# A change to a kernel

A Trainium2 kernel in Tile for eight cores. Each change is traced through the code before it is run; then its result is given, and at the end why.

## The inputs

From the reference program:

~~~python
kernel_name = 'mk_seq_postln_d1_jaxref_r8_fe4c9a'
~~~

The reference program's inputs, by name, type and shape, before any split over the cores:

~~~text
L0_attn_X: bfloat16 [32, 256, 128]
L0_attn_Wq: bfloat16 [2, 8, 128, 16]
L0_attn_Wk: bfloat16 [2, 8, 128, 16]
L0_attn_Wv: bfloat16 [2, 8, 128, 16]
L0_attn_W_G: bfloat16 [2, 128, 128]
L0_attn_W_O: bfloat16 [2, 128, 128]
L0_attn_gn_w: bfloat16 [2, 128]
L0_attn_gn_b: bfloat16 [2, 128]
L0_attn_ln1_w: bfloat16 [2, 128]
L0_attn_ln1_b: bfloat16 [2, 128]
L0_attn_ln2_w: bfloat16 [2, 128]
L0_attn_ln2_b: bfloat16 [2, 128]
L0_attn_ffn_w1: bfloat16 [2, 128, 512]
L0_attn_ffn_b1: bfloat16 [2, 512]
L0_attn_ffn_w2: bfloat16 [2, 512, 128]
L0_attn_ffn_b2: bfloat16 [2, 128]
L0_ffn_ln_g: bfloat16 [128]
L0_ffn_ln_b: bfloat16 [128]
L0_ffn_wq: bfloat16 [128, 128]
L0_ffn_wk: bfloat16 [128, 128]
L0_ffn_wv: bfloat16 [128, 128]
L0_ffn_wo: bfloat16 [128, 128]
L0_ffn_gate_w: bfloat16 [8, 128]
L0_ffn_w1: bfloat16 [8, 128, 512]
L0_ffn_b1: bfloat16 [8, 512]
L0_ffn_w2: bfloat16 [8, 512, 128]
L0_ffn_b2: bfloat16 [8, 128]
~~~

## The kernel

This version passes the check below. Parts that the changes do not touch are left out, as marked.

~~~python
import numpy as np
import ml_dtypes
import concourse.bass as bass
from concourse import mybir
F32 = mybir.dt.float32
BF16 = mybir.dt.bfloat16
I32 = mybir.dt.int32
OP = mybir.AluOpType
AF = mybir.ActivationFunctionType
X = mybir.AxisListType.X
EPS = 1e-5
RET_BIAS = 15.0
MOE_BIAS = 0.0
D = 128
L = 256
HEADS = 8
HD = 16
def input_shard_spec():
    c8 = ("core_a", "core_b", "hbm")
    c4 = ("core_b", "hbm")
    return {
        "L0_attn_X": (c8, None, None),
        "L0_ffn_w1": (c4, None, None),
        "L0_ffn_b1": (c4, None),
        "L0_ffn_w2": (c4, None, None),
        "L0_ffn_b2": (c4, None),
    }
def _tables():
    half = HD // 2
    pos = np.arange(L, dtype=np.float64)
    base = (np.arange(0, HD, 2, dtype=np.float64) + 0.4 * HD) / (1.4 * HD)
    sc = base[None, :] ** (pos / 512.0)[:, None]
    inv = 1.0 / 10000.0 ** (np.arange(half, dtype=np.float64) / half)
    ang = pos[:, None] * inv[None, :]
    gam = (1.0 - np.exp(np.linspace(np.log(1 / 32), np.log(1 / 64), HEADS))).astype(np.float32)
    lg = np.log(gam.astype(np.float64))
    sgn = np.tile(np.array([-1.0, 1.0]), half)
    dup = lambda t: np.repeat(t, 2, axis=-1)
    out = []
    for s, g in ((sc, 1.0), (1.0 / sc, -1.0)):
        c = dup(np.cos(ang) * s)
        n = dup(np.sin(ang) * s) * sgn[None, :]
        dec = np.exp(g * lg[:, None] * (pos - 128.0)[None, :])
        for t in (c, n):
            full = dec[:, :, None] * t[None, :, :]
            out.append(full.transpose(0, 2, 1).reshape(D, L))
    return np.stack(out, axis=1)
def _constants():
    tab = _tables()
    p = np.arange(128)
    ident = np.eye(128)
    caus = (p[None, :] >= p[:, None]).astype(np.float64)
    blk = (p[None, :] // HD == p[:, None] // HD).astype(np.float64)
    perm = np.zeros((128, 2, 2, 128))
    for c in range(2):
        for q in range(128):
            perm[q, c, q % 2, 64 * c + q // 2] = 1.0
    bf = np.concatenate(
        [ident, tab.reshape(128, -1), caus, blk, perm.reshape(128, -1)], axis=1
    ).astype(ml_dtypes.bfloat16)
    m2 = np.stack([(p // HD) % 2 == 0, (p // HD) % 2 == 1], axis=1)
    m8 = np.stack([(p // 4) % 8 == j for j in range(8)], axis=1)
    f = np.concatenate([m2, m8], axis=1).astype(np.float32)
    return bf, f
PE, ACT, DVE, POOL = "pe", "act", "dve", "pool"
class Buf:
    def __init__(self, tag=None):
        self.tag, self.tile, self.first, self.last = tag, None, None, None
        self.writers, self.readers = [], []
class Op:
    def __init__(self, alts, prio, table, avail, name):
        self.alts, self.bias, self.table, self.avail, self.name = alts, prio, table, avail, name
        self.deps, self.succ, self.alloc, self.free = set(), [], [], []
        self.start = self.end = self.eng = None
        self.cp = None
class Plan:
    SLOTS = {"A": 2, "B": 4, "pt": 6}
    SWITCH = 1.283
    EPS = 0.15
    def __init__(self):
        self.ops = []
    def op(self, eng, dur, fn, r=(), w=(), prio=0.0, table=None, avail=0.0, after=(), name=""):
        alts = [(eng, dur, fn)] if isinstance(eng, str) else [(e, d, fn) for e, d in eng]
        o = Op(alts, prio, table, avail, name)
        for b in r:
            o.deps.update(b.writers)
        for b in w:
            o.deps.update(b.writers)
            o.deps.update(b.readers)
        o.deps.update(after)
        o.deps.discard(None)
        for b in list(r) + list(w):
            if b.tag:
                if b.first is None:
                    b.first = o
                b.last = o
        for b in r:
            b.readers.append(o)
        for b in w:
            b.writers.append(o)
        for b in set(list(r) + list(w)):
            if b.tag:
                self.bufs = getattr(self, "bufs", [])
                if b not in self.bufs:
                    self.bufs.append(b)
        self.ops.append(o)
        return o
    @staticmethod
    def lat(a, b):
        if a == PE:
            return 0.03 if b == PE else 0.25
        if b == PE:
            return 0.2
        if a == b:
            return 0.03 if a == ACT else 0.125
        return 0.15
    def schedule(self):
        for b in self.bufs:
            b.first.alloc.append(b)
            b.last.free.append(b)
        for o in self.ops:
            for d in o.deps:
                d.succ.append(o)
        for o in reversed(self.ops):
            d = min(x[1] for x in o.alts)
            o.cp = d + max((x.cp + self.lat(o.alts[0][0], x.alts[0][0]) for x in o.succ), default=0.0)
        free = {k: [0.0] * n for k, n in self.SLOTS.items()}
        clock = {PE: 0.0, ACT: 0.0, DVE: 0.0, POOL: 0.0}
        table = None
        need = {o: len(o.deps) for o in self.ops}
        ready = [o for o in self.ops if not o.deps]
        order = []
        while ready:
            cands = []
            for o in ready:
                t = o.avail
                ok = True
                cnt = {}
                for b in o.alloc:
                    cnt[b.tag] = cnt.get(b.tag, 0) + 1
                for k, n in cnt.items():
                    if len(free[k]) < n:
                        ok = False
                    else:
                        t = max(t, sorted(free[k])[n - 1])
                if not ok:
                    continue
                best = None
                for e, d, fn in o.alts:
                    r = t
                    for p in o.deps:
                        r = max(r, p.end + self.lat(p.eng, e))
                    st = max(r, clock[e])
                    sw = e == ACT and o.table is not None and table is not None and table not in o.table
                    if best is None or st + d < best[0] + best[2] - 1e-9:
                        best = (st, e, d, fn, sw)
                cands.append((best, o))
            if not cands:
                raise RuntimeError("plan deadlock")
            eff = lambda c: c[0][0] + (self.SWITCH if c[0][4] else 0.0)
            lo = min(cands, key=lambda c: eff(c))
            e = lo[0][1]
            lim = eff(lo) + self.EPS
            pool = [c for c in cands if c[0][1] == e and (eff(c) <= lim or (c[0][4] and c[0][0] <= lim and c[1].cp + c[1].bias > lo[1].cp + lo[1].bias))]
            (st, e, d, fn, sw), o = max(pool, key=lambda c: c[1].cp + c[1].bias)
            if sw:
                st += self.SWITCH
            if e == ACT and o.table is not None and (table is None or table not in o.table):
                table = o.table[0]
            o.start, o.end, o.eng, o.fn = st, st + d, e, fn
            clock[e] = o.end
            for b in o.alloc:
                free[b.tag].sort()
                free[b.tag].pop(0)
            for b in o.free:
                free[b.tag].append(o.end + 0.25)
            ready.remove(o)
            order.append(o)
            for x in o.succ:
                need[x] -= 1
                if need[x] == 0:
                    ready.append(x)
        assert len(order) == len(self.ops)
        order.sort(key=lambda o: o.start)
        return order
def kernel(tc, ins, outs):
    nc = tc.nc
    V, S, P, T = nc.vector, nc.scalar, nc.gpsimd, nc.tensor
    cb_np, cf_np = _constants()
    cb_d = nc.inline_tensor(cb_np, name="kconst_bf")
    cf_d = nc.inline_tensor(cf_np, name="kconst_f32")
    groups = [[0], [1], [2], [3]]
# ... lines 193 to 199 left out
    ):
        x0 = cp.tile([128, 8, 128], BF16, name="x0")
        xd = ins["L0_attn_X"][:, :, :].rearrange("b (t p) d -> p (b t) d", p=128)
        cb = cp.tile([128, cb_np.shape[1]], BF16, name="cb")
        cf = cp.tile([128, cf_np.shape[1]], F32, name="cf")
        ident = cb[:, 0:128]
        tabs = [cb[:, 128 + 256 * i : 384 + 256 * i] for i in range(4)]
        caus = cb[:, 1152:1280]
        blk = cb[:, 1280:1408]
        perm = cb[:, 1408:1920].rearrange("p (c t q) -> p c t q", c=2, t=2)
        m2 = cf[:, 0:2]
        m8 = cf[:, 2:10]
        def load(name, src, shape, dt=BF16, eng=None):
            t = cp.tile(shape, dt, name=name)
            (eng or nc.sync).dma_start(out=t[:], in_=src)
            return t
        def loadx(g, eng):
            a, b = g[0] * 2, g[-1] * 2 + 2
            eng.dma_start(out=x0[:, a:b, :], in_=xd[:, a:b, :])
        hw = {n: cp.tile([128, 2, 128], BF16, name=n) for n in ("Wq", "Wk", "Wv")}
        def loadw(n, l, eng):
            eng.dma_start(
                out=hw[n][:, l, :].rearrange("d (h e) -> d h e", h=HEADS),
                in_=ins["L0_attn_" + n][l, :, :, :].rearrange("h d e -> d h e"),
            )
        vs = cp.tile([30, 128], BF16, name="vs")
        loadx(groups[0], nc.sync)
        nc.scalar.dma_start(out=cb[:, 0:128], in_=cb_d[:, 0:128])
        nc.scalar.dma_start(out=vs[0:2, :], in_=ins["L0_attn_ln1_w"][:, :])
        nc.scalar.dma_start(out=vs[2:4, :], in_=ins["L0_attn_ln1_b"][:, :])
# ... lines 230 to 233 left out
        nc.sync.dma_start(out=vs[8:10, :], in_=ins["L0_attn_ln2_w"][:, :])
        nc.sync.dma_start(out=vs[10:12, :], in_=ins["L0_attn_ln2_b"][:, :])
        nc.scalar.dma_start(out=vs[12:20, :], in_=ins["L0_attn_ffn_b1"][:, :].rearrange("l (k p) -> (l k) p", p=128))
        nc.sync.dma_start(out=vs[20:28, :], in_=ins["L0_ffn_b1"][:, :].rearrange("l (k p) -> (l k) p", p=128))
        nc.sync.dma_start(out=vs[28:29, :], in_=ins["L0_ffn_ln_g"][:].unsqueeze(0))
        nc.sync.dma_start(out=vs[29:30, :], in_=ins["L0_ffn_ln_b"][:].unsqueeze(0))
        nc.scalar.dma_start(out=cb[:, 128:1920], in_=cb_d[:, 128:1920])
        loadw("Wv", 0, nc.sync)
        WG = load("WG", ins["L0_attn_W_G"][:, :, :].rearrange("l d e -> d l e"), [128, 2, 128], eng=nc.scalar)
        nc.sync.dma_start(out=cf[:], in_=cf_d[:, :])
        WO = load("WO", ins["L0_attn_W_O"][:, :, :].rearrange("l d e -> d l e"), [128, 2, 128])
        for g in groups[1:]:
            loadx(g, nc.sync)
# ... lines 247 to 255 left out
        vf = cp.tile([128, 30], F32, name="vf")
# ... lines 257 to 261 left out
        OPA = plan.op
        E = {ACT: S, DVE: V, POOL: P}
        hs = {n: cp.tile([128, 2, 128], BF16, name=n + "s") for n in ("Wq", "Wk")}
        WvC = cp.tile([128, 2, 128], BF16, name="WvC")
        vm = cp.tile([128, 16], F32, name="vm")
        WOh = cp.tile([128, 2, 128], BF16, name="WOh")
        WOb = cp.tile([128, 2, 128], BF16, name="WOb")
        zero = cp.tile([128, 128], BF16, name="zero")
        W = {(n, l): Buf() for n in ("q", "k", "v", "o") for l in range(2)}
        def prep(l):
            pr = 0.0 if l == 0 else -12.0
            av = 6.0 if l == 0 else 14.0
            for n, key in (("Wq", "q"), ("Wk", "k")):
                src = hw[n][:, l, :].rearrange("d (a two) -> d a two", two=2)
                dst = hs[n][:, l, :].rearrange("d (a two) -> d a two", two=2)
                for i in range(2):
                    OPA([(DVE, 0.13), (POOL, 0.18)] if l == 0 else POOL, 0.18,
                        lambda e, dst=dst, src=src, i=i: E[e].tensor_copy(out=dst[:, :, i], in_=src[:, :, 1 - i]),
                        w=[W[key, l]], prio=pr, avail=av)
# ... lines 281 to 283 left out
            OPA(DVE, 0.2, lambda e: V.scalar_tensor_tensor(
                out=WvC[:, l, :].rearrange("d (h e) -> d h e", h=8),
                in0=vm[:, 8 * l : 8 * l + 8].unsqueeze(2).to_broadcast([128, 8, 16]),
                scalar=-1.0 / HD, in1=w3, op0=OP.mult, op1=OP.add,
            ), w=[W["v", l]], prio=pr, avail=av + 1)
            OPA(POOL, 0.26, lambda e: P.tensor_scalar(out=WOh[:, l, :], in0=WO[:, l, :], scalar1=0.5, scalar2=1.0, op0=OP.mult, op1=OP.mult), w=[W["o", l]], prio=pr, avail=10.0)
            OPA(POOL, 0.34, lambda e: P.tensor_scalar(out=WOb[:, l, :], in0=WO[:, l, :], scalar1=gnb[l], scalar2=0.5, op0=OP.mult, op1=OP.mult), w=[W["o", l]], prio=pr, avail=10.0)
        wqh = cp.tile([128, 128], BF16, name="wqh")
        vaug = [kp.tile([128, 2 * len(g), 32, 5], BF16, name=f"vaug{gi}") for gi, g in enumerate(groups)]
        B2 = Buf()
        def prep2():
            OPA(POOL, 0.26, lambda e: P.tensor_scalar(out=wqh[:], in0=fw["wq"][:], scalar1=0.5, scalar2=1.0, op0=OP.mult, op1=OP.mult), w=[B2], prio=-15.0, avail=14.0)
            OPA(POOL, 0.2, lambda e: P.memset(zero[:], 0.0), w=[B2], prio=-15.0)
            for gi in range(len(groups)):
                OPA(POOL, 0.25, lambda e, gi=gi: P.memset(vaug[gi][:, :, :, 4], 1.0), w=[B2], prio=-15.0)
        class Ctx:
            def __init__(self, bt):
                self.gi = bt
                self.a = 2 * bt
                self.ne = DVE if bt in DVE_NEWTON else POOL
            def t(self, tag, shape, dt=BF16, bufs=None):
                kw = {} if bufs is None else {"bufs": bufs}
                return wp.tile(shape, dt, tag=f"{tag}{self.gi}", name=f"{tag}{self.gi}", **kw)
        DVE_NEWTON = (0, 2)
        N, NT = 256, 2
        EXPT = ("exp",)
        GELT = ("gelu",)
        TANT = ("gelu", "exp")
        PS = {
            "A": lambda: pa.tile([128, 2, 512], F32, tag="A", name="psA"),
            "B": lambda: pb.tile([128, 512], F32, tag="B", name="psB"),
            "pt": lambda: ep.tile([128, 2, 512], BF16, tag="pt", name="pt"),
        }
        def tl(b):
            if b.tile is None:
                b.tile = PS[b.tag]()
            return b.tile
        class SB(Buf):
            def __init__(self, c, tag, shape, dt=BF16, bufs=None):
                super().__init__()
                self.mk = lambda: c.t(tag, shape, dt, bufs)
        def sb(b):
            if b.tile is None:
                b.tile = b.mk()
            return b.tile
        VF = Buf()
        pvs = Buf("B")
        OPA(PE, 0.1, lambda e: T.transpose(tl(pvs)[:].bitcast(BF16)[:, 0:30], vs[:, :], ident[0:30, 0:30]), w=[pvs], avail=5.0, prio=50)
        OPA(DVE, 0.1, lambda e: V.tensor_copy(out=vf[:], in_=tl(pvs)[:].bitcast(BF16)[:, 0:30]), r=[pvs], w=[VF], prio=50)
        def newton(c, y, ve, h, n, e, pr):
            G = V if e == DVE else P
# ... lines 335 to 346 left out
                    def st1(_, a=a, cur=cur):
                        for k in range(n):
                            yk = f(cur)[:, k : k + 1]
                            G.tensor_scalar(out=f(a)[:, k : k + 1], in0=yk, scalar1=f(h)[:, k : k + 1], scalar2=yk, op0=OP.mult, op1=OP.mult)
# ... lines 351 to 360 left out
        def rsqrt(c, v, vap, n, tag, pr, eps=EPS, scale=1.0, e=None):
            e = e or c.ne
            G = V if e == DVE else P
            tiny = 0.075 if e == DVE else 0.155
            ve, h, y = SB(c, "rs_ve", [128, 64], F32), SB(c, "rs_h", [128, 64], F32), SB(c, tag, [128, 64], F32)
            OPA(e, tiny, lambda _: G.tensor_scalar(out=sb(ve)[:, 0:n], in0=vap(), scalar1=scale, scalar2=eps, op0=OP.mult, op1=OP.add), r=[v], w=[ve], prio=pr)
            OPA(e, tiny, lambda _: G.tensor_scalar(out=sb(h)[:, 0:n], in0=vap(), scalar1=-0.5 * scale, scalar2=-0.5 * eps, op0=OP.mult, op1=OP.add), r=[v], w=[h], prio=pr)
            newton(c, y, ve, h, n, e, pr)
            return y
        def ln_stats(c, src, sap, pr):
            st, mv = SB(c, "bst", [128, NT, 6], F32), SB(c, "bmv", [128, NT, 2], F32)
            for t in range(NT):
                OPA(DVE, 0.2, lambda _, t=t: V.bn_stats(out=sb(st)[:, t, :], in_=sap()[:, t, :]), r=[src], w=[st] if t == 0 else [st], prio=pr)
            def agg(_):
                for t in range(NT):
                    V.bn_aggr(out=sb(mv)[:, t, :], in_=sb(st)[:, t, :])
            OPA(DVE, 0.15, agg, r=[st], w=[mv], prio=pr)
            return mv
        def ln_norm(c, src, sap, mv, r, rap, tag, pr, d):
            dst = SB(c, tag, [128, NT, 128])
            def go(_):
                for t in range(NT):
                    V.tensor_scalar(
                        out=sb(dst)[:, t, :], in0=sap()[:, t, :], scalar1=sb(mv)[:, t, 0:1], scalar2=rap(t),
                        op0=OP.subtract, op1=OP.mult,
                    )
            OPA(DVE, d * NT, go, r=[src, mv, r], w=[dst], prio=pr)
            return dst
        def transp(src, pr, tag="B"):
            ps = Buf("B")
            def go(_):
                v = tl(ps)[:].bitcast(BF16)
                for t in range(NT):
                    T.transpose(v[:, t * 128 : t * 128 + 128], sb(src)[:, t, :], ident)
            OPA(PE, 0.22, go, r=[src], w=[ps], prio=pr)
            return ps, lambda: tl(ps)[:].bitcast(BF16)[:, 0:N]
        def affine_T(c, xn, w, b, tag, pr):
            ps, ap = transp(xn, pr)
            hT = SB(c, tag, [128, N])
            def go(e):
                if e == DVE:
                    V.tensor_scalar(out=sb(hT)[:], in0=ap(), scalar1=w, scalar2=b, op0=OP.mult, op1=OP.add)
                else:
                    S.activation(sb(hT)[:], ap(), AF.Identity, bias=b, scale=w)
            OPA([(DVE, 0.32), (ACT, 0.45)], 0, go, r=[ps, VF], w=[hT], prio=pr)
            return hT
        def layernorm_T(c, src, sap, w, b, tag, pr, stat=None, stat_ap=None):
            mv = ln_stats(c, stat or src, stat_ap or sap, pr)
            r = rsqrt(c, mv, lambda: sb(mv)[:, :, 1], NT, "lnr", pr)
            xn = ln_norm(c, src, sap, mv, r, lambda t: sb(r)[:, t : t + 1], "xn", pr, 0.223)
            return affine_T(c, xn, w, b, tag, pr)
        def evac(dst, dap, src, sap, pr, n=N):
            def go(e):
                if e == ACT:
                    S.activation(dap(), sap(), AF.Copy)
                else:
                    V.tensor_copy(out=dap(), in_=sap())
            OPA([(ACT, 0.05 + n * 0.000833), (DVE, 0.068 + n / 960.0)], 0, go, r=[src], w=[dst], prio=pr)
        def ffn(c, hT, w1, bias, w2, b2t, resid, pr, permute=False):
            gts, hs_ = [], []
            for k0 in (0, 2):
                ps = Buf("B")
                def mm(_, ps=ps, k0=k0):
                    for k in range(2):
                        T.matmul(tl(ps)[:, k * N : k * N + N], lhsT=w1[:, (k0 + k) * 128 : (k0 + k) * 128 + 128], rhs=sb(hT)[:], start=True, stop=True, skip_group_check=True)
# ... lines 426 to 434 left out
            def second(half):
                for t in range(NT):
                    for k in range(2):
                        g = sb(gts[half])[:, k, :]
                        w = g.rearrange("p (q two) -> p two q", two=2)[:, t, :] if permute else g[:, t * 128 : t * 128 + 128]
                        T.matmul(o3()[:, t, :], lhsT=w, rhs=w2[:, 2 * half + k, :], start=False, stop=(half == 1 and k == 1), skip_group_check=True)
            def go0(_):
                T.matmul(o3(), lhsT=ident, rhs=b2t.unsqueeze(1).to_broadcast([128, NT, 128]), start=True, stop=False, skip_group_check=True)
                for _b, rap in resid:
                    rr = rap()
                    if permute:
                        for t in range(NT):
                            for ch in range(2):
                                T.matmul(o3()[:, t, :], lhsT=perm[:, ch, t, :], rhs=rr[:, ch, :], start=False, stop=False, skip_group_check=True)
                    else:
                        T.matmul(o3(), lhsT=ident, rhs=rr, start=False, stop=False, skip_group_check=True)
                second(0)
            OPA(PE, 0.22 + len(resid) * (0.44 if permute else 0.22) + 0.44, go0, r=[gts[0]] + [b for b, _ in resid], w=[o], prio=pr, after=[hs_[1]])
            OPA(PE, 0.44, lambda _: second(1), r=[gts[1]], w=[o], prio=pr)
            return o, o3
        def retention(c, l, xin, xap, pr, stat=None, stat_ap=None):
            hT = layernorm_T(c, xin, xap, l1w[l], l1b[l], "hT", pr, stat, stat_ap)
            qk = []
            for i, (n, key) in enumerate((("Wk", "k"), ("Wq", "q"))):
                q = SB(c, "rot" + n, [128, N])
                tb = cb[:, 640 - 512 * i : 1152 - 512 * i]
                ps = Buf("B")
                def mm(_, ps=ps, n=n):
                    T.matmul(tl(ps)[:, 0:N], lhsT=hw[n][:, l, :], rhs=sb(hT)[:], start=True, stop=True, skip_group_check=True)
                    T.matmul(tl(ps)[:, N : 2 * N], lhsT=hs[n][:, l, :], rhs=sb(hT)[:], start=True, stop=True, skip_group_check=True)
                OPA(PE, 0.44, mm, r=[hT, W[key, l]], w=[ps], prio=pr)
                ab = SB(c, "rotAB", [128, 512], bufs=2)
                OPA(DVE, 0.6, lambda _, ps=ps, ab=ab, tb=tb: V.tensor_tensor(out=sb(ab)[:], in0=tl(ps)[:], in1=tb, op=OP.mult), r=[ps], w=[ab], prio=pr, avail=7.0)
                OPA([(DVE, 0.2), (POOL, 0.6)], 0, lambda e, ab=ab, q=q: E[e].tensor_tensor(out=sb(q)[:], in0=sb(ab)[:, 0:N], in1=sb(ab)[:, N : 2 * N], op=OP.add), r=[ab], w=[q], prio=pr)
                qk.append(q)
            k, q = qk
            kE = SB(c, "kE", [128, 2, N])
            kEs = [Buf(), Buf()]
            for i in range(2):
                OPA([(DVE, 0.2), (POOL, 0.45)], 0, lambda e, i=i: E[e].tensor_scalar(
                    out=sb(kE)[:, i, :], in0=sb(k)[:], scalar1=m2[:, i : i + 1], scalar2=1.0, op0=OP.mult, op1=OP.mult),
                    r=[k], w=[kEs[i]], prio=pr)
            pv = Buf("B")
            def mmv(_):
                for t in range(NT):
                    T.matmul(tl(pv)[:, t * 128 : t * 128 + 128], lhsT=sb(hT)[:, t * 128 : t * 128 + 128], rhs=WvC[:, l, :], start=True, stop=True, skip_group_check=True)
            OPA(PE, 0.22, mmv, r=[hT, W["v", l]], w=[pv], prio=pr)
            v = SB(c, "v", [128, NT, 128])
            evac(v, lambda: sb(v)[:], pv, lambda: tl(pv)[:, 0:N].rearrange("p (t d) -> p t d", d=128), pr)
            pk = Buf("B")
            OPA(PE, 0.11, lambda _: T.transpose(tl(pk)[:].bitcast(BF16)[:, 0:128], sb(k)[:, 0:128], ident), r=[k], w=[pk], prio=pr)
            kt = SB(c, "kt", [128, 128])
            evac(kt, lambda: sb(kt)[:], pk, lambda: tl(pk)[:].bitcast(BF16)[:, 0:128], pr, 128)
            pst = Buf("B")
            OPA(PE, 0.11, lambda _: T.matmul(tl(pst)[:, 0:128], lhsT=sb(kt)[:], rhs=sb(v)[:, 0, :], start=True, stop=True, skip_group_check=True), r=[kt, v], w=[pst], prio=pr)
            st = SB(c, "st", [128, 128])
            OPA(DVE, 0.2, lambda _: V.tensor_tensor(out=sb(st)[:], in0=tl(pst)[:, 0:128], in1=blk, op=OP.mult), r=[pst], w=[st], prio=pr)
            pms = []
            for gp in range(2):
                ps = Buf("A")
                def sc(_, gp=gp, ps=ps):
                    for ch in range(2):
                        for va in range(2):
                            for gg in range(2):
                                r0 = 32 * (2 * gp + gg)
                                tok = ch * 128
                                T.matmul(
                                    tl(ps)[:, gg, (2 * ch + va) * 128 : (2 * ch + va) * 128 + 128],
                                    lhsT=sb(kE)[r0 : r0 + 32, va, tok : tok + 128], rhs=sb(q)[r0 : r0 + 32, tok : tok + 128],
                                    start=True, stop=True,
                                )
                OPA(PE, 0.6, sc, r=[kEs[0], kEs[1], q], w=[ps], prio=pr)
                m = SB(c, f"pm{gp}", [128, 8, 128])
                p8 = lambda ps=ps: tl(ps)[:].rearrange("p a (c n) -> p (a c) n", n=128)
                if gp == 0:
                    OPA(DVE, 1.135, lambda _, m=m, p8=p8: V.tensor_tensor(out=sb(m)[:], in0=p8(), in1=caus.unsqueeze(1).to_broadcast([128, 8, 128]), op=OP.mult), r=[ps], w=[m], prio=pr)
                else:
                    OPA(ACT, 0.904, lambda _, m=m, p8=p8: S.activation(sb(m)[:], p8(), AF.Copy), r=[ps], w=[m], prio=pr)
                    OPA(POOL, 1.04, lambda _, m=m: P.affine_select(
                        out=sb(m)[:], in_=sb(m)[:], pattern=[[0, 8], [1, 128]], compare_op=OP.is_ge, fill=0.0,
                        base=0, channel_multiplier=-1), w=[m], prio=pr)
                pms.append(m)
            pg = Buf("B")
            OPA(PE, 0.22, lambda _: T.matmul(tl(pg)[:, 0:N], lhsT=WG[:, l, :], rhs=sb(hT)[:], start=True, stop=True, skip_group_check=True), r=[hT], w=[pg], prio=pr)
            th, g2 = SB(c, "th", [128, N]), SB(c, "g2", [128, N])
            OPA(ACT, 0.27, lambda _: S.activation(sb(th)[:], tl(pg)[:, 0:N], AF.Tanh, scale=0.5), r=[pg], w=[th], prio=pr, table=TANT)
            OPA(DVE, 0.335, lambda _: V.scalar_tensor_tensor(out=sb(g2)[:], in0=sb(th)[:], scalar=1.0, in1=tl(pg)[:, 0:N], op0=OP.add, op1=OP.mult), r=[th, pg], w=[g2], prio=pr)
            py = Buf("B")
            def pvm(ch):
                y4 = tl(py)[:, 0:N]
                if ch == 1:
                    T.matmul(y4[:, 128:256], lhsT=sb(q)[:, 128:256], rhs=sb(st)[:], start=True, stop=False, skip_group_check=True)
                for h in range(8):
                    m = sb(pms[h // 4])
                    sl = ((h // 2) % 2) * 4 + 2 * ch + h % 2
                    T.matmul(
                        y4[:, ch * 128 + 16 * h : ch * 128 + 16 * h + 16], lhsT=m[:, sl, :], rhs=sb(v)[:, ch, 16 * h : 16 * h + 16],
                        start=(ch == 0), stop=True, skip_group_check=True,
                    )
            def pvall(_):
                pvm(0)
                pvm(1)
            OPA(PE, 0.6, pvall, r=pms + [v, st, q], w=[py], prio=pr)
            sq = SB(c, "sq", [128, N], F32)
            OPA(ACT, 0.264, lambda _: S.activation(sb(sq)[:], tl(py)[:, 0:N], AF.Square), r=[py], w=[sq], prio=pr)
            ss = SB(c, "ss", [128, NT * 8], F32)
            OPA(DVE, 0.335, lambda _: V.tensor_reduce(out=sb(ss)[:], in_=sb(sq)[:].rearrange("p (a e) -> p a e", e=16), axis=X, op=OP.add), r=[sq], w=[ss], prio=pr)
            rg = rsqrt(c, ss, lambda: sb(ss)[:], NT * 8, "rg", pr, scale=1.0 / HD)
            z = SB(c, "z", [128, NT, 128])
            OPA(DVE, 0.335, lambda _: V.tensor_tensor(
                out=sb(z)[:].rearrange("p t (h e) -> p (t h) e", e=16),
                in0=tl(py)[:, 0:N].rearrange("p (a e) -> p a e", e=16), in1=sb(rg)[:, 0 : NT * 8].unsqueeze(2).to_broadcast([128, NT * 8, 16]), op=OP.mult,
            ), r=[py, rg], w=[z], prio=pr)
            pz, pzap = transp(z, pr)
            u = SB(c, "u", [128, N])
            OPA(DVE, 0.4, lambda _: V.scalar_tensor_tensor(out=sb(u)[:], in0=pzap(), scalar=gnw[l], in1=sb(g2)[:], op0=OP.mult, op1=OP.mult), r=[pz, g2, VF], w=[u], prio=pr)
            po = Buf("B")
            o3 = lambda: tl(po)[:, 0:N].rearrange("p (t d) -> p t d", d=128)
            def out(_):
                T.matmul(o3(), lhsT=ident, rhs=xap(), start=True, stop=False, skip_group_check=True)
                for t in range(NT):
                    s = slice(t * 128, t * 128 + 128)
                    T.matmul(tl(po)[:, s], lhsT=sb(g2)[:, s], rhs=WOb[:, l, :], start=False, stop=False, skip_group_check=True)
                for t in range(NT):
                    s = slice(t * 128, t * 128 + 128)
                    T.matmul(tl(po)[:, s], lhsT=sb(u)[:, s], rhs=WOh[:, l, :], start=False, stop=True, skip_group_check=True)
            OPA(PE, 0.66, out, r=[u, g2, W["o", l], xin], w=[po], prio=pr)
            x1 = SB(c, "x1", [128, NT, 128])
            evac(x1, lambda: sb(x1)[:], po, o3, pr)
            h2 = layernorm_T(c, x1, lambda: sb(x1)[:], l2w[l], l2b[l], "hT2", pr, po, o3)
            resid = [(x1, lambda: sb(x1)[:])]
            if l == 1:
                resid.append((X0, lambda: x0[:, c.a : c.a + NT, :]))
            return ffn(c, h2, W1[:, l, :], b1[:, l, :], W2[:, l, :, :], b2[:, l, :], resid, pr, l == 1)
        def softmax_pre(c, z, zap, pr):
            mv = ln_stats(c, z, zap, pr)
            e = c.ne
            G = V if e == DVE else P
            tiny = 0.075 if e == DVE else 0.155
            ve, h, rr = (SB(c, n, [128, 2, NT], F32) for n in ("ve2", "h2", "rr2"))
            for i, (m, a) in enumerate(((1.0 + EPS, EPS * EPS), (1.0, EPS))):
                OPA(e, tiny, lambda _, i=i, m=m, a=a: G.tensor_scalar(out=sb(ve)[:, i, :], in0=sb(mv)[:, :, 1], scalar1=m, scalar2=a, op0=OP.mult, op1=OP.add), r=[mv], w=[ve], prio=pr)
                OPA(e, tiny, lambda _, i=i, m=m, a=a: G.tensor_scalar(out=sb(h)[:, i, :], in0=sb(mv)[:, :, 1], scalar1=-0.5 * m, scalar2=-0.5 * a, op0=OP.mult, op1=OP.add), r=[mv], w=[h], prio=pr)
            newton(c, rr, ve, h, 2 * NT, e, pr)
            xn = ln_norm(c, z, zap, mv, rr, lambda t: sb(rr)[:, 0, t : t + 1], "xn", pr, 0.32)
            xT = affine_T(c, xn, lg[:, 0:1], lg[:, 1:2], "hT", pr)
            c.xm = ln_norm(c, z, zap, mv, rr, lambda t: sb(rr)[:, 1, t : t + 1], "xm", pr, 0.32)
            c.q, k = SB(c, "sq_q", [128, N]), SB(c, "sk", [128, N])
            for wt, d in ((fw["wk"], k), (wqh, c.q)):
                ps = Buf("B")
                OPA(PE, 0.22, lambda _, ps=ps, wt=wt: T.matmul(tl(ps)[:, 0:N], lhsT=wt[:], rhs=sb(xT)[:], start=True, stop=True, skip_group_check=True), r=[xT, B2], w=[ps], prio=pr)
                evac(d, lambda d=d: sb(d)[:], ps, lambda ps=ps: tl(ps)[:, 0:N], pr)
            kx = SB(c, "kx", [128, 8, N])
            c.kx, c.kxs = kx, [Buf() for _ in range(8)]
            for j in range(8):
                OPA([(DVE, 0.2), (POOL, 0.45)], 0, lambda e, j=j: E[e].tensor_scalar(
                    out=sb(kx)[:, j, :], in0=sb(k)[:], scalar1=m8[:, j : j + 1], scalar2=1.0, op0=OP.mult, op1=OP.mult), r=[k], w=[c.kxs[j]], prio=pr)
            pv = Buf("B")
            def mmv(_):
                for t in range(NT):
                    T.matmul(tl(pv)[:, t * 128 : t * 128 + 128], lhsT=sb(xT)[:, t * 128 : t * 128 + 128], rhs=fw["wv"][:], start=True, stop=True, skip_group_check=True)
            OPA(PE, 0.22, mmv, r=[xT], w=[pv], prio=pr)
            c.va = Buf()
            evac(c.va, lambda: vaug[c.gi][:, :, :, 0:4], pv, lambda: tl(pv)[:, 0:N].rearrange("p (t h d) -> p t h d", t=NT, d=4), pr)
        last_exp = [None]
        def attention(c, pr):
            acc = Buf("B")
            zop = OPA(PE, 0.27, lambda _: T.matmul(tl(acc)[:, 0:320], lhsT=zero[:], rhs=cb[:, 0:320], start=True, stop=False, skip_group_check=True), r=[B2, c.kxs[0]], w=[acc], prio=pr)
            for j in range(8):
                for rp in range(2):
                    ps, pt = Buf("A"), Buf("pt")
                    def sc(_, j=j, rp=rp, ps=ps):
                        for kb in range(2):
                            for rr in range(2):
                                r0 = 32 * (2 * rp + rr)
                                T.matmul(
                                    tl(ps)[:, rr, kb * L : kb * L + L],
                                    lhsT=sb(c.kx)[r0 : r0 + 32, j, kb * 128 : kb * 128 + 128],
                                    rhs=sb(c.q)[r0 : r0 + 32, :], start=True, stop=True,
                                )
                    OPA(PE, 0.53, sc, r=[c.kxs[j], c.q], w=[ps], prio=pr)
                    last_exp[0] = OPA(ACT, 0.904, lambda _, ps=ps, pt=pt: S.activation(tl(pt)[:], tl(ps)[:], AF.Exp), r=[ps], w=[pt], prio=pr, table=EXPT, after=[last_exp[0]])
                    def pvm(_, j=j, rp=rp, pt=pt):
                        for rr in range(2):
                            h = 8 * (2 * rp + rr) + j
                            for qb in range(2):
                                for kb in range(2):
                                    T.matmul(
                                        tl(acc)[:, qb * 160 + 5 * h : qb * 160 + 5 * h + 5],
                                        lhsT=tl(pt)[:, rr, kb * L + qb * 128 : kb * L + qb * 128 + 128],
                                        rhs=vaug[c.gi][:, kb, h, :], start=False, stop=(kb == 1), skip_group_check=True,
                                    )
                    OPA(PE, 0.32, pvm, r=[pt, c.va, B2], w=[acc], prio=pr)
            a4 = lambda: tl(acc)[:, 0:320].rearrange("p (a e) -> p a e", e=5)
            rc, on = SB(c, "rc", [128, 64], F32), SB(c, "on", [128, 2, 128])
            OPA(DVE, 0.5, lambda _: V.reciprocal(out=sb(rc)[:], in_=a4()[:, :, 4]), r=[acc], w=[rc], prio=pr)
            OPA(DVE, 0.335, lambda _: V.tensor_tensor(
                out=sb(on)[:].rearrange("p t (h d) -> p (t h) d", d=4), in0=a4()[:, :, 0:4],
                in1=sb(rc)[:].unsqueeze(2).to_broadcast([128, 64, 4]), op=OP.mult), r=[acc, rc], w=[on], prio=pr)
            po, pap = transp(on, pr)
            c.oT = SB(c, "oT", [128, N])
            evac(c.oT, lambda: sb(c.oT)[:], po, pap, pr)
        od = outs[0][:, :, :].rearrange("(r b) (p t) d -> b p r (t d)", r=8, p=128)
        def moe(c, pr):
            e = c.gi // 2
            ps = Buf("B")
            def mm(_):
                T.matmul(tl(ps)[:, 0:N], lhsT=fw["wo"][:], rhs=sb(c.oT)[:], start=True, stop=False, skip_group_check=True)
                for t in range(NT):
                    T.matmul(tl(ps)[:, t * 128 : t * 128 + 128], lhsT=sb(c.xm)[:, t, :], rhs=ident, start=False, stop=True, skip_group_check=True)
            OPA(PE, 0.44, mm, r=[c.oT, c.xm], w=[ps], prio=pr)
            xf = SB(c, "xf", [128, N])
            evac(xf, lambda: sb(xf)[:], ps, lambda: tl(ps)[:, 0:N], pr)
            z, zap = ffn(c, xf, E1[:, e, :], e1[:, e, :], E2[:, e, :, :], e2[:, e, :], [(c.xm, lambda: sb(c.xm)[:])], pr)
            mv = ln_stats(c, z, zap, pr)
            r = rsqrt(c, mv, lambda: sb(mv)[:, :, 1], NT, "lnr", pr, e=DVE)
            y = ln_norm(c, z, zap, mv, r, lambda t: sb(r)[:, t : t + 1], "y", pr, 0.32)
            def send(_):
                ev = kp.tile([128, 8, N], BF16, name=f"ev{c.gi}")
                with tc.collective(replica_groups=[list(range(8))], shared_outs=[ev[:]], sems=1) as cc:
                    (recv,) = cc.sems
                    inc = cc.remote_dma_broadcast_einops(
                        ev[:], sb(y)[:].rearrange("p t d -> p (t d)"), remote_sem=recv, repeat="R p f -> S p R f"
                    )
                    cc.wait_inc(recv, inc, acquire=[ev[:]])
                for hf in range(2):
                    nc.sync.dma_start(out=od[c.gi][:, 4 * hf : 4 * hf + 4, :], in_=ev[:, 4 * hf : 4 * hf + 4, :])
# ... lines 662 to 682 left out
~~~

## The check

Each version is built for the chip and then run in the instruction-level simulator with its race detector on. The run must end, and the outputs must be finite and agree with the reference within bounds. A version can fail by a data race, a semaphore race, a deadlock, NaN or inf, wrong values, a read of memory that it has not written, or a refusal by the build. The simulator fills memory that was never written with NaN and refuses most reads of bytes that still belong to an earlier tile. Tile gives a tile its slot at its first write; tiles of one tag take their slots in the order in which the code first writes them, while other ready work may be reordered; a deadlock over slots is found when the kernel is built.

## Change 1, to the kernel above

~~~diff
--- before.py
+++ after.py
@@ -49,7 +49,7 @@
     tab = _tables()
     p = np.arange(128)
     ident = np.eye(128)
-    caus = (p[None, :] >= p[:, None]).astype(np.float64)
+    caus = (np.arange(64)[None, :] >= (p % 64)[:, None]).astype(np.float64)
     blk = (p[None, :] // HD == p[:, None] // HD).astype(np.float64)
     perm = np.zeros((128, 2, 2, 128))
     for c in range(2):
@@ -76,7 +76,8 @@
 class Plan:
     SLOTS = {"A": 2, "B": 4, "pt": 6}
     SWITCH = 1.283
-    EPS = 0.15
+    EPS = 0.02
+    MODE = 0.13
     def __init__(self):
         self.ops = []
     def op(self, eng, dur, fn, r=(), w=(), prio=0.0, table=None, avail=0.0, after=(), name=""):
@@ -125,6 +126,7 @@
             d = min(x[1] for x in o.alts)
             o.cp = d + max((x.cp + self.lat(o.alts[0][0], x.alts[0][0]) for x in o.succ), default=0.0)
         free = {k: [0.0] * n for k, n in self.SLOTS.items()}
+        mode = [("full",)]
         clock = {PE: 0.0, ACT: 0.0, DVE: 0.0, POOL: 0.0}
         table = None
         need = {o: len(o.deps) for o in self.ops}
@@ -154,6 +156,9 @@
                     sw = e == ACT and o.table is not None and table is not None and table not in o.table
                     if best is None or st + d < best[0] + best[2] - 1e-9:
                         best = (st, e, d, fn, sw)
+                    if e == PE:
+                        cost = self.MODE if (o.table or ("full",)) != mode[0] else 0.0
+                        best = (st + cost, e, d, fn, False)
                 cands.append((best, o))
             if not cands:
                 raise RuntimeError("plan deadlock")
@@ -167,6 +172,8 @@
                 st += self.SWITCH
             if e == ACT and o.table is not None and (table is None or table not in o.table):
                 table = o.table[0]
+            if e == PE:
+                mode[0] = o.table or ("full",)
             o.start, o.end, o.eng, o.fn = st, st + d, e, fn
             clock[e] = o.end
             for b in o.alloc:
@@ -204,9 +211,9 @@
         cf = cp.tile([128, cf_np.shape[1]], F32, name="cf")
         ident = cb[:, 0:128]
         tabs = [cb[:, 128 + 256 * i : 384 + 256 * i] for i in range(4)]
-        caus = cb[:, 1152:1280]
-        blk = cb[:, 1280:1408]
-        perm = cb[:, 1408:1920].rearrange("p (c t q) -> p c t q", c=2, t=2)
+        caus = cb[:, 1152:1216]
+        blk = cb[:, 1216:1344]
+        perm = cb[:, 1344:1856].rearrange("p (c t q) -> p c t q", c=2, t=2)
         m2 = cf[:, 0:2]
         m8 = cf[:, 2:10]
         def load(name, src, shape, dt=BF16, eng=None):
@@ -237,7 +244,7 @@
         nc.sync.dma_start(out=vs[20:28, :], in_=ins["L0_ffn_b1"][:, :].rearrange("l (k p) -> (l k) p", p=128))
         nc.sync.dma_start(out=vs[28:29, :], in_=ins["L0_ffn_ln_g"][:].unsqueeze(0))
         nc.sync.dma_start(out=vs[29:30, :], in_=ins["L0_ffn_ln_b"][:].unsqueeze(0))
-        nc.scalar.dma_start(out=cb[:, 128:1920], in_=cb_d[:, 128:1920])
+        nc.scalar.dma_start(out=cb[:, 128:1856], in_=cb_d[:, 128:1856])
         loadw("Wv", 0, nc.sync)
         WG = load("WG", ins["L0_attn_W_G"][:, :, :].rearrange("l d e -> d l e"), [128, 2, 128], eng=nc.scalar)
         nc.sync.dma_start(out=cf[:], in_=cf_d[:, :])
@@ -290,12 +297,12 @@
             OPA(POOL, 0.34, lambda e: P.tensor_scalar(out=WOb[:, l, :], in0=WO[:, l, :], scalar1=gnb[l], scalar2=0.5, op0=OP.mult, op1=OP.mult), w=[W["o", l]], prio=pr, avail=10.0)
         wqh = cp.tile([128, 128], BF16, name="wqh")
         vaug = [kp.tile([128, 2 * len(g), 32, 5], BF16, name=f"vaug{gi}") for gi, g in enumerate(groups)]
-        B2 = Buf()
+        B2, ZB, VA = Buf(), Buf(), Buf()
+        OPA(POOL, 0.2, lambda e: P.memset(zero[:], 0.0), w=[ZB])
         def prep2():
             OPA(POOL, 0.26, lambda e: P.tensor_scalar(out=wqh[:], in0=fw["wq"][:], scalar1=0.5, scalar2=1.0, op0=OP.mult, op1=OP.mult), w=[B2], prio=-15.0, avail=14.0)
-            OPA(POOL, 0.2, lambda e: P.memset(zero[:], 0.0), w=[B2], prio=-15.0)
             for gi in range(len(groups)):
-                OPA(POOL, 0.25, lambda e, gi=gi: P.memset(vaug[gi][:, :, :, 4], 1.0), w=[B2], prio=-15.0)
+                OPA(POOL, 0.25, lambda e, gi=gi: P.memset(vaug[gi][:, :, :, 4], 1.0), w=[VA], prio=-15.0)
         class Ctx:
             def __init__(self, bt):
                 self.gi = bt
@@ -482,59 +489,70 @@
             v = SB(c, "v", [128, NT, 128])
             evac(v, lambda: sb(v)[:], pv, lambda: tl(pv)[:, 0:N].rearrange("p (t d) -> p t d", d=128), pr)
             pk = Buf("B")
-            OPA(PE, 0.11, lambda _: T.transpose(tl(pk)[:].bitcast(BF16)[:, 0:128], sb(k)[:, 0:128], ident), r=[k], w=[pk], prio=pr)
-            kt = SB(c, "kt", [128, 128])
-            evac(kt, lambda: sb(kt)[:], pk, lambda: tl(pk)[:].bitcast(BF16)[:, 0:128], pr, 128)
+            def trk(_):
+                for t in range(NT):
+                    T.transpose(tl(pk)[:].bitcast(BF16)[:, t * 128 : t * 128 + 128], sb(k)[:, t * 128 : t * 128 + 128], ident)
+            OPA(PE, 0.22, trk, r=[k], w=[pk], prio=pr)
+            kt = SB(c, "kt", [128, NT, 128])
+            evac(kt, lambda: sb(kt)[:], pk, lambda: tl(pk)[:].bitcast(BF16)[:, 0:N].rearrange("p (t d) -> p t d", d=128), pr)
             pst = Buf("B")
-            OPA(PE, 0.11, lambda _: T.matmul(tl(pst)[:, 0:128], lhsT=sb(kt)[:], rhs=sb(v)[:, 0, :], start=True, stop=True, skip_group_check=True), r=[kt, v], w=[pst], prio=pr)
-            st = SB(c, "st", [128, 128])
-            OPA(DVE, 0.2, lambda _: V.tensor_tensor(out=sb(st)[:], in0=tl(pst)[:, 0:128], in1=blk, op=OP.mult), r=[pst], w=[st], prio=pr)
-            pms = []
-            for gp in range(2):
-                ps = Buf("A")
-                def sc(_, gp=gp, ps=ps):
-                    for ch in range(2):
-                        for va in range(2):
+            def stm(_):
+                for i, (t, n) in enumerate(((0, 64), (0, 128), (1, 64))):
+                    T.matmul(tl(pst)[:, i * 128 : i * 128 + 128], lhsT=sb(kt)[0:n, t, :], rhs=sb(v)[0:n, t, :], start=True, stop=True, skip_group_check=True)
+            OPA(PE, 0.4, stm, r=[kt, v], w=[pst], prio=pr)
+            st = SB(c, "st", [128, 3, 128])
+            OPA(DVE, 0.47, lambda _: V.tensor_tensor(
+                out=sb(st)[:], in0=tl(pst)[:, 0:384].rearrange("p (s d) -> p s d", s=3),
+                in1=blk.unsqueeze(1).to_broadcast([128, 3, 128]), op=OP.mult), r=[pst], w=[st], prio=pr)
+            ps = Buf("A")
+            def sc(_, ps=ps):
+                for gp in range(2):
+                    for va in range(2):
+                        for t in range(NT):
                             for gg in range(2):
-                                r0 = 32 * (2 * gp + gg)
-                                tok = ch * 128
-                                T.matmul(
-                                    tl(ps)[:, gg, (2 * ch + va) * 128 : (2 * ch + va) * 128 + 128],
-                                    lhsT=sb(kE)[r0 : r0 + 32, va, tok : tok + 128], rhs=sb(q)[r0 : r0 + 32, tok : tok + 128],
-                                    start=True, stop=True,
-                                )
-                OPA(PE, 0.6, sc, r=[kEs[0], kEs[1], q], w=[ps], prio=pr)
-                m = SB(c, f"pm{gp}", [128, 8, 128])
-                p8 = lambda ps=ps: tl(ps)[:].rearrange("p a (c n) -> p (a c) n", n=128)
-                if gp == 0:
-                    OPA(DVE, 1.135, lambda _, m=m, p8=p8: V.tensor_tensor(out=sb(m)[:], in0=p8(), in1=caus.unsqueeze(1).to_broadcast([128, 8, 128]), op=OP.mult), r=[ps], w=[m], prio=pr)
-                else:
-                    OPA(ACT, 0.904, lambda _, m=m, p8=p8: S.activation(sb(m)[:], p8(), AF.Copy), r=[ps], w=[m], prio=pr)
-                    OPA(POOL, 1.04, lambda _, m=m: P.affine_select(
-                        out=sb(m)[:], in_=sb(m)[:], pattern=[[0, 8], [1, 128]], compare_op=OP.is_ge, fill=0.0,
-                        base=0, channel_multiplier=-1), w=[m], prio=pr)
-                pms.append(m)
+                                for hf in range(2):
+                                    r0 = 32 * (2 * gp + gg)
+                                    tok = t * 128 + hf * 64
+                                    col = ((gp * 2 + va) * 2 + t) * 64
+                                    T.matmul(
+                                        tl(ps)[64 * hf : 64 * hf + 64, gg, col : col + 64],
+                                        lhsT=sb(kE)[r0 : r0 + 32, va, tok : tok + 64], rhs=sb(q)[r0 : r0 + 32, tok : tok + 64],
+                                        start=True, stop=True, skip_group_check=True, tile_position=(r0, 64 * hf),
+                                    )
+            sco = OPA(PE, 0.6, sc, r=[kEs[0], kEs[1], q], w=[ps], prio=pr, table=("r32",))
+            pm = SB(c, "pm", [128, 16, 64])
+            OPA(DVE, 1.135, lambda _: V.tensor_tensor(
+                out=sb(pm)[:], in0=tl(ps)[:].rearrange("p a (c n) -> p (a c) n", n=64),
+                in1=caus.unsqueeze(1).to_broadcast([128, 16, 64]), op=OP.mult), r=[ps], w=[pm], prio=pr)
             pg = Buf("B")
             OPA(PE, 0.22, lambda _: T.matmul(tl(pg)[:, 0:N], lhsT=WG[:, l, :], rhs=sb(hT)[:], start=True, stop=True, skip_group_check=True), r=[hT], w=[pg], prio=pr)
             th, g2 = SB(c, "th", [128, N]), SB(c, "g2", [128, N])
             OPA(ACT, 0.27, lambda _: S.activation(sb(th)[:], tl(pg)[:, 0:N], AF.Tanh, scale=0.5), r=[pg], w=[th], prio=pr, table=TANT)
             OPA(DVE, 0.335, lambda _: V.scalar_tensor_tensor(out=sb(g2)[:], in0=sb(th)[:], scalar=1.0, in1=tl(pg)[:, 0:N], op0=OP.add, op1=OP.mult), r=[th, pg], w=[g2], prio=pr)
             py = Buf("B")
-            def pvm(ch):
+            def state(_):
                 y4 = tl(py)[:, 0:N]
-                if ch == 1:
-                    T.matmul(y4[:, 128:256], lhsT=sb(q)[:, 128:256], rhs=sb(st)[:], start=True, stop=False, skip_group_check=True)
-                for h in range(8):
-                    m = sb(pms[h // 4])
-                    sl = ((h // 2) % 2) * 4 + 2 * ch + h % 2
+                T.matmul(y4, lhsT=zero[:], rhs=cb[:, 0:N], start=True, stop=False, skip_group_check=True)
+                T.matmul(y4[:, 128:256], lhsT=sb(q)[:, 128:256], rhs=sb(st)[:, 1, :], start=False, stop=False, skip_group_check=True)
+                for t in range(NT):
                     T.matmul(
-                        y4[:, ch * 128 + 16 * h : ch * 128 + 16 * h + 16], lhsT=m[:, sl, :], rhs=sb(v)[:, ch, 16 * h : 16 * h + 16],
-                        start=(ch == 0), stop=True, skip_group_check=True,
+                        y4[64:128, t * 128 : t * 128 + 128], lhsT=sb(q)[:, t * 128 + 64 : t * 128 + 128], rhs=sb(st)[:, 2 * t, :],
+                        start=False, stop=False, skip_group_check=True, tile_position=(0, 64),
                     )
-            def pvall(_):
-                pvm(0)
-                pvm(1)
-            OPA(PE, 0.6, pvall, r=pms + [v, st, q], w=[py], prio=pr)
+            OPA(PE, 0.6, state, r=[st, q, ZB], w=[py], prio=pr, after=[sco])
+            def diag(_):
+                y4 = tl(py)[:, 0:N]
+                for t in range(NT):
+                    for h in range(8):
+                        gg, gp, va = (h // 2) % 2, h // 4, h % 2
+                        for hf in range(2):
+                            r0 = 64 * hf
+                            T.matmul(
+                                y4[r0 : r0 + 64, t * 128 + 16 * h : t * 128 + 16 * h + 16],
+                                lhsT=sb(pm)[r0 : r0 + 64, gg * 8 + (gp * 2 + va) * 2 + t, :], rhs=sb(v)[r0 : r0 + 64, t, 16 * h : 16 * h + 16],
+                                start=False, stop=True, skip_group_check=True, tile_position=(r0, r0),
+                            )
+            OPA(PE, 0.6, diag, r=[pm, v], w=[py], prio=pr, table=("r64",))
             sq = SB(c, "sq", [128, N], F32)
             OPA(ACT, 0.264, lambda _: S.activation(sb(sq)[:], tl(py)[:, 0:N], AF.Square), r=[py], w=[sq], prio=pr)
             ss = SB(c, "ss", [128, NT * 8], F32)
@@ -599,7 +617,7 @@
         last_exp = [None]
         def attention(c, pr):
             acc = Buf("B")
-            zop = OPA(PE, 0.27, lambda _: T.matmul(tl(acc)[:, 0:320], lhsT=zero[:], rhs=cb[:, 0:320], start=True, stop=False, skip_group_check=True), r=[B2, c.kxs[0]], w=[acc], prio=pr)
+            zop = OPA(PE, 0.27, lambda _: T.matmul(tl(acc)[:, 0:320], lhsT=zero[:], rhs=cb[:, 0:320], start=True, stop=False, skip_group_check=True), r=[ZB, c.kxs[0]], w=[acc], prio=pr)
             for j in range(8):
                 for rp in range(2):
                     ps, pt = Buf("A"), Buf("pt")
@@ -612,7 +630,7 @@
                                     lhsT=sb(c.kx)[r0 : r0 + 32, j, kb * 128 : kb * 128 + 128],
                                     rhs=sb(c.q)[r0 : r0 + 32, :], start=True, stop=True,
                                 )
-                    OPA(PE, 0.53, sc, r=[c.kxs[j], c.q], w=[ps], prio=pr)
+                    OPA(PE, 0.45, sc, r=[c.kxs[j], c.q], w=[ps], prio=pr, table=("r32",))
                     last_exp[0] = OPA(ACT, 0.904, lambda _, ps=ps, pt=pt: S.activation(tl(pt)[:], tl(ps)[:], AF.Exp), r=[ps], w=[pt], prio=pr, table=EXPT, after=[last_exp[0]])
                     def pvm(_, j=j, rp=rp, pt=pt):
                         for rr in range(2):
@@ -624,7 +642,7 @@
                                         lhsT=tl(pt)[:, rr, kb * L + qb * 128 : kb * L + qb * 128 + 128],
                                         rhs=vaug[c.gi][:, kb, h, :], start=False, stop=(kb == 1), skip_group_check=True,
                                     )
-                    OPA(PE, 0.32, pvm, r=[pt, c.va, B2], w=[acc], prio=pr)
+                    OPA(PE, 0.2, pvm, r=[pt, c.va, VA], w=[acc], prio=pr)
             a4 = lambda: tl(acc)[:, 0:320].rearrange("p (a e) -> p a e", e=5)
             rc, on = SB(c, "rc", [128, 64], F32), SB(c, "on", [128, 2, 128])
             OPA(DVE, 0.5, lambda _: V.reciprocal(out=sb(rc)[:], in_=a4()[:, :, 4]), r=[acc], w=[rc], prio=pr)
~~~

### Trace

1. The hunks in order.
- `caus` shrinks to a [128, 64] mask.
- `Plan` gets `EPS = 0.02`, `MODE` and a `mode` state for PE candidates.
- `caus`, `blk`, `perm` offsets and the `cb` DMA end move to 1216, 1344 and 1856.
- `B2` splits into `B2`, `ZB`, `VA`, and the memset of `zero` moves out of `prep2`.
- Retention: `kt` covers both token tiles, `st` becomes [128, 3, 128], one "A" tile replaces two, `pm` is [128, 16, 64], and `state` and `diag` replace `pvall`.
- Attention: `zop` reads `ZB`, `pvm` reads `VA`, and durations and mode labels change.

2. Constants. ident takes 128 columns and the tables 4·256 = 1024, so `caus` starts at 1152. Adding 64, 128 and 512 gives 1216, 1344 and 1856. The numpy concatenation has the same widths, and `cb[:, 128:1856]` covers the remainder. The mask is `query >= p % 64`, with key on the partition and query on the column, which is right for a diagonal 64-block in either half.

3. Plan. Could a PE label enter the ACT table logic? `sw` requires `e == ACT`, and so does the assignment `table = o.table[0]`. PE ops have one alternative, so replacing `best` by `(st + cost, e, d, fn, False)` selects the same function, later. Starts never precede the ends of dependencies, so sorting by start keeps dependency order. Closed.

4. `ZB`, `VA`, `B2`. The memset of `zero` is traced before any retention op and writes `ZB`; both `state` and `zop` read `ZB`. The memsets of vaug's column 4 write `VA`, read by `pvm`, while columns 0:4 come through `c.va`. `wqh` stays under `B2`, which the `wqh` matmul reads. The call to `prep2` is in left-out lines and its position is not altered by the diff. Each buffer retains its named writer.

5. Keys and state. `trk` transposes tokens 0–127 and 128–255 into bf16 columns 0:256 of `pk`, and `kt` is [128, 2, 128]. `stm` writes three 128-column blocks: tokens 0–63 (i=0), tokens 0–127 (i=1) and tokens 128–191 (i=2). That is 384·4 = 1536 B, inside one bank. Each has `start=True` on its own columns with nothing accumulating, so cleared bits do not matter. The `st` multiply has one PSUM input and a `blk` broadcast, legal for VectorE.

6. `state` arithmetic. The zero matmul with `start=True` covers columns 0:256 on all partitions and sets the bits. Then queries 128–255 add `st[:,1]`, meaning all of the first 128 tokens. For t=0, rows 64:128 add `st[:,0]`; for t=1 they add `st[:, 2]`. Together with the diagonal blocks this is the full causal sum. `q` is feature-major, so `lhsT` [128, 64] gives 64 output partitions, matching position (0, 64). The values are right.

7. `diag` arithmetic. The score column is `((gp*2+va)*2+t)*64`: first 0, for gp=1, va=0, t=0 it is 256, last 448, ending at 512. Flattened, the slot is `gg*8 + (gp*2+va)*2+t`, the index used by `diag`. Head h=5 gives gp=1, gg=0, va=1: rows from r0=64 hold heads 4 and 5, and `m2` with va=1 keeps head 5. Operands start at partitions 0 and 64, outputs too, matching `(r0, r0)`. All flags are `start=False` after `state` in the same buffer. The indexing is right.

8. Slots. Could holding `py` from `state` to `diag` exhaust the four "B" slots? `state` carries `after=[sco]`, so the "A" tile is already held; `v` is already evacuated because `st` depends on it. Between them only the DVE `pm` multiply remains, which needs no new PSUM slot. No cycle arises there. SBUF falls by one `pm` tile per context (2 KiB), while `st` and `kt` grow by 512 B and 256 B per partition.

9. Row tiles and banks in `sc`. The earlier code used a fresh "A" tile for each gp, with gg selecting the bank: row tiles 0 and 32 in one tile's banks, 64 and 96 in the other's. Now `ps = Buf("A")` is taken once outside `for gp`. The tile is [128, 2, 512] F32, so gg selects one of two 2 KiB banks. Bank 0 receives r0=0 (gp=0) and r0=64 (gp=1); bank 1 receives r0=32 and r0=96.

10. Does something order those pairs? By hand, the matmuls with index 12–15 (gp=0, va=1, t=1) have positions (0,0), (0,64), (32,0), (32,64). Index 16, the first of gp=1, has (64,0) and writes partitions 0:64 of bank 0, columns 256:320. Index 12 wrote partitions 0:64 of bank 0, columns 192:256. Their array tiles are disjoint, so the two can run concurrently. The Trainium skill's TensorE page gives about 4 ns between starts on distinct tiles, so index 16 starts near 16 ns after index 12, while 64 columns at 2.4 GHz take about 27 ns. In-order completion does not separate the streaming intervals.

11. Do disjoint columns save it? The PSUM page of the Trainium skill says different row tiles may not access one bank at the same time, and reports the collision error for two row tiles in one bank × quadrant. Here the quadrants coincide (0–63 with 0–63), and the columns per matmul are many. Tile orders two TensorE instructions by queue only, which is not enough across row tiles. No other engine's instruction or wait stands between index 15 and 16, since all 32 matmuls are issued in one `sc` call. The suspicion follows through to a bank conflict.

12. Other mixed positions. In `diag`, (0,0) and (64,64) share the bank of `py` but write partitions 0:64 and 64:128, different quadrants; that is weaker ground for a conflict. In `state`, (0,64) uses all 128 rows, so it overlaps every row tile. Attention's `sc` keeps one row tile per bank in each fresh tile. A 32×64 tile shape starts on legal 32-multiples; the Trainium skill does not say that it is refused.

13. Weighing. Values, offsets, written bits and slots check out. The fault is the merged score tile: rows 0 and 64 write bank 0, rows 32 and 96 bank 1, with only queue order between them. It recurs in every retention call. What remains uncertain is whether the simulator flags the pair four matmuls apart. The forecast is a PSUM bank conflict, reported as a race at the gp boundary of `sc`.

Verdict before the run: it fails with a data race (chance of passing: 40 in 100).

### Result

The version failed with a data race.

~~~text
concourse.bass_interp.WorkerRaceCondition: Worker process crashed during simulation: 1 (exit code 1), 2 (exit code 1), 3 (exit code 1), 4 (exit code 1), 5 (exit code 1), 6 (exit code 1), 7 (exit code 1), 8 (exit code 1)
Worker 1 raised bass_rust.PsumBankConflict: PSUM bank conflict (core 0): PE WRITE(psA_359) and the earlier PE WRITE(psA_359) both use PSUM bank 0, partitions 0-31, and nothing orders them: the earlier instruction is PE instruction #68 and engine PE is only synchronized with PE instructions through #30. PSUM collision: two Tensor Engine matmuls from different row tiles (stationary operands at SBUF partitions 0 and 64, tiling mode 32x64) write the same PSUM bank quadrant (partitions 0-63 and 0-63) without ordering. The PE array runs different row tiles of one tiling mode concurrently; on trn2 th [cut]
Prior Instruction I-372 :  PE Matmult out=[dt.float32@psA_359_set+192:[[1024, 64], [1, 64]]] in=[dt.bfloat16@rotWq0_342_set+128:[[256, 32], [1, 64]], dt.bfloat16@kE0_347_set+384:[[512, 32], [1, 64]]] start_tensor_calc=True stop_tensor_calc=True tile_size=(32, 64) tile_position=(0, 0) ldweights=False  layer=timed_kernel
Current Instruction I-376 :  PE Matmult out=[dt.float32@psA_359_set+256:[[1024, 64], [1, 64]]] in=[dt.bfloat16@rotWq0_342_set+16384:[[256, 32], [1, 64]], dt.bfloat16@kE0_347_set+32768:[[512, 32], [1, 64]]] start_tensor_calc=True stop_tensor_calc=True tile_size=(32, 64) tile_position=(64, 0) ldweights=False  layer=timed_kernel
Prior Instruction Traceback:
File "kernel.py", line 699, in kernel
o.fn(o.eng)
File "kernel.py", line 517, in sc
T.matmul(
~~~

## Trying a fix

Steps 9 to 11 found this. The message pairs indices 12 and 16 of `sc`, I-372 and I-376, row tiles 0 and 64, both in bank 0 of `psA_359`; its end is cut. A repair must give each row tile its own bank, hence one "A" tile per `gp`.

~~~diff
--- before.py
+++ after.py
@@ -505,7 +505,9 @@
                 out=sb(st)[:], in0=tl(pst)[:, 0:384].rearrange("p (s d) -> p s d", s=3),
                 in1=blk.unsqueeze(1).to_broadcast([128, 3, 128]), op=OP.mult), r=[pst], w=[st], prio=pr)
-            ps = Buf("A")
-            def sc(_, ps=ps):
-                for gp in range(2):
+            pm = SB(c, "pm", [128, 16, 64])
+            scs = []
+            for gp in range(2):
+                ps = Buf("A")
+                def sc(_, gp=gp, ps=ps):
                     for va in range(2):
                         for t in range(NT):
@@ -514,5 +516,5 @@
                                     r0 = 32 * (2 * gp + gg)
                                     tok = t * 128 + hf * 64
-                                    col = ((gp * 2 + va) * 2 + t) * 64
+                                    col = (va * 2 + t) * 128
                                     T.matmul(
                                         tl(ps)[64 * hf : 64 * hf + 64, gg, col : col + 64],
@@ -520,9 +522,8 @@
                                         start=True, stop=True, skip_group_check=True, tile_position=(r0, 64 * hf),
                                     )
-            sco = OPA(PE, 0.6, sc, r=[kEs[0], kEs[1], q], w=[ps], prio=pr, table=("r32",))
-            pm = SB(c, "pm", [128, 16, 64])
-            OPA(DVE, 1.135, lambda _: V.tensor_tensor(
-                out=sb(pm)[:], in0=tl(ps)[:].rearrange("p a (c n) -> p (a c) n", n=64),
-                in1=caus.unsqueeze(1).to_broadcast([128, 16, 64]), op=OP.mult), r=[ps], w=[pm], prio=pr)
+                scs.append(OPA(PE, 0.3, sc, r=[kEs[0], kEs[1], q], w=[ps], prio=pr, table=("r32",)))
+                OPA(DVE, 0.6, lambda _, gp=gp, ps=ps: V.tensor_tensor(
+                    out=sb(pm)[:, 8 * gp : 8 * gp + 8, :], in0=tl(ps)[:].rearrange("p a (c n) -> p (a c) n", n=128)[:, :, 0:64],
+                    in1=caus.unsqueeze(1).to_broadcast([128, 8, 64]), op=OP.mult), r=[ps], w=[pm], prio=pr)
             pg = Buf("B")
             OPA(PE, 0.22, lambda _: T.matmul(tl(pg)[:, 0:N], lhsT=WG[:, l, :], rhs=sb(hT)[:], start=True, stop=True, skip_group_check=True), r=[hT], w=[pg], prio=pr)
@@ -540,5 +541,5 @@
                         start=False, stop=False, skip_group_check=True, tile_position=(0, 64),
                     )
-            OPA(PE, 0.6, state, r=[st, q, ZB], w=[py], prio=pr, after=[sco])
+            OPA(PE, 0.6, state, r=[st, q, ZB], w=[py], prio=pr, after=scs)
             def diag(_):
                 y4 = tl(py)[:, 0:N]
@@ -550,5 +551,5 @@
                             T.matmul(
                                 y4[r0 : r0 + 64, t * 128 + 16 * h : t * 128 + 16 * h + 16],
-                                lhsT=sb(pm)[r0 : r0 + 64, gg * 8 + (gp * 2 + va) * 2 + t, :], rhs=sb(v)[r0 : r0 + 64, t, 16 * h : 16 * h + 16],
+                                lhsT=sb(pm)[r0 : r0 + 64, gp * 8 + gg * 4 + va * 2 + t, :], rhs=sb(v)[r0 : r0 + 64, t, 16 * h : 16 * h + 16],
                                 start=False, stop=True, skip_group_check=True, tile_position=(r0, r0),
                             )
~~~

Each bank of an "A" tile now sees one row tile, and a reused slot waits for the VectorE read. Blocks sit 128 columns apart, so the eight slots still flatten and only written columns are read; `diag` follows the new index. Both score tiles precede `state`, so `py` holds no slot they need. The remaining risk is `diag` after `state` in one bank under another tiling mode, which the first fault may have hidden, and a changed plan order. Chance of passing: 72 in 100.

The patched version passed the check.

The run confirms that the patched version passes; it was not run on a chip. The patch cures the fault and gives up the single score tile and single mask multiply; the [128, 64] mask and half-blocks stay. "A repair must give each row tile its own bank" is too strong: a real wait between the two groups would also do. "A reused slot waits for the VectorE read" omits attention, whose "A" tiles ScalarE reads (`AF.Exp`).

## Why change 1 failed

By the Trainium skill's PSUM page, different row tiles may not access one bank at the same time, and software must order them. Before the change, a fresh "A" tile per `gp` with `gg` as its bank gave each bank one row tile; the merged tile gives bank 0 row tiles 0 and 64 and bank 1 row tiles 32 and 96, with only queue order between them. A chip would be exposed too: that page reports error 1004 at 4 or more fp32 columns per matmul for such writes; these have 64.

The trace in hindsight. Steps 9 to 11 decided it, and they hold on recount.

The doubt in step 13, whether a pair four matmuls apart is flagged, is settled: it is.

Step 12's weaker ground, `diag`'s (0,0) and (64,64) in one bank, is settled for this check: the patched version keeps those positions and passed. They write partitions 0-63 and 64-127, so no quadrant is shared.

Step 8 recounts as well. The two old masks took 4096 B per partition together and [128, 16, 64] takes 2048 B; `st` grows from 256 to 768 B and `kt` from 256 to 512 B. The patched version keeps these sizes, since both score tiles feed the same `pm`.

To carry over. When row-tiled matmuls write PSUM, and above all when a change merges their tiles, list for each bank and quadrant the row tiles that reach it; two different ones of one tiling mode with only TensorE queue order between them can collide.
